# Setup phase re-pipelined by weight chunk and half, weight-product accumulators moved to other PSUM banks, and the last group's attend, normalise and store split per tile

A Trainium2 kernel in raw Bass, reviewed for correctness before it was run.

## The reference

~~~python
import numpy as np
import jax
import jax.numpy as jnp
def _softmax(x, axis=-1):
    return jax.nn.softmax(x, axis=axis)
def _gelu(x):
    return jax.nn.gelu(x, approximate=True)
def _silu(x):
    return jax.nn.silu(x)
def _sigmoid(x):
    return jax.nn.sigmoid(x)
def _layernorm(x, axis=-1, eps=1e-05):
    m = jnp.mean(x, axis=axis, keepdims=True)
    v = jnp.var(x, axis=axis, keepdims=True)
    return (x - m) / jnp.sqrt(v + eps)
def _scatter_add(tgt, idx, src, axis=0):
    return tgt.at[idx].add(src)
def _segment_sum(src, seg, n):
    return jax.ops.segment_sum(src, seg, n)
kernel_name = 'mk_adj_resnorm_d1_adj_r2_3b2b76'
def setup_inputs(seed: int=0):
    np.random.seed(seed)
    _w = jnp.asarray
    def _rec_inputs():
        import jax
        import jax.numpy as jnp
        _gk = jax.random.key(seed)
        x = -0.0002422 + 1 * jax.random.normal(jax.random.fold_in(_gk, 1), (128, 64, 512), jnp.float32)
        _a = jax.random.bernoulli(jax.random.fold_in(_gk, 2), 0.125, (128, 64, 64))
        _a = jnp.logical_or(_a, jnp.swapaxes(_a, -1, -2))
        _a = jnp.logical_or(_a, jnp.eye(64, dtype=bool))
        adj = _a.astype(jnp.int32)
        return (x, adj)
    x, adj = _rec_inputs()
    def _L0_gnn_setup():
        import jax, jax.numpy as jnp
        import numpy as np
        IN_DIM = 512
        OUT_DIM = 512
        BATCH = 128
        NUM_OBJS = 100
        key = jax.random.key(seed)
        k1, k2, k3, k4, k5 = jax.random.split(key, 5)
        stdv = 1.0 / np.sqrt(OUT_DIM)
        feature = jax.random.normal(k1, (BATCH, NUM_OBJS, IN_DIM), dtype=jnp.float32)
        graph = jax.random.randint(k2, (BATCH, NUM_OBJS, NUM_OBJS), 0, 2, dtype=jnp.int32)
        weight = jax.random.uniform(k3, (IN_DIM, OUT_DIM), dtype=jnp.float32, minval=-stdv, maxval=stdv)
        wq = jax.random.uniform(k4, (IN_DIM, OUT_DIM), dtype=jnp.float32, minval=-stdv, maxval=stdv)
        wk = jax.random.uniform(k5, (IN_DIM, OUT_DIM), dtype=jnp.float32, minval=-stdv, maxval=stdv)
        return {'feature': feature, 'graph': graph, 'weight': weight, 'wq': wq, 'wk': wk}
    _L0_gnn_all = _L0_gnn_setup()
    _L0_gnn_in = {k: v for k, v in _L0_gnn_all.items() if k in ('weight', 'wq', 'wk')}
    del _L0_gnn_all
    return {'x': x, 'adj': adj, 'L0_gnn_weight': _L0_gnn_in['weight'], 'L0_gnn_wq': _L0_gnn_in['wq'], 'L0_gnn_wk': _L0_gnn_in['wk']}
def reference(x, adj, L0_gnn_weight, L0_gnn_wq, L0_gnn_wk):
    import jax
    import jax.numpy as jnp
    def _L0_gnn_ref(feature, graph, weight, wq, wk):
        import jax, jax.numpy as jnp
        import numpy as np
        IN_DIM = 512
        OUT_DIM = 512
        BATCH = 128
        NUM_OBJS = 100
        output = jnp.einsum('bni,io->bno', feature, weight)
        q = jnp.einsum('bni,io->bno', feature, wq)
        k = jnp.einsum('bni,io->bno', feature, wk)
        alpha = jnp.einsum('bno,bmo->bnm', q, k)
        alpha = jnp.maximum(alpha, 0.0) * (graph != 0).astype(alpha.dtype)
        alpha = jax.nn.softmax(alpha, axis=1)
        return jnp.einsum('bnm,bmo->bno', alpha, output)
    x = _layernorm(x + _L0_gnn_ref(x, adj, L0_gnn_weight, L0_gnn_wq, L0_gnn_wk), axis=-1)
    return x
_drawn_inputs = setup_inputs
def setup_inputs(seed=0):
    import zlib
    import numpy as np
    out = dict(_drawn_inputs(seed))
    spreads = {}
    factors = {}
    for name, (base, spread) in spreads.items():
        noise = np.random.default_rng([zlib.crc32(name.encode()), seed]).standard_normal(out[name].shape)
        drawn = base * np.exp(spread * noise) if base else spread * noise
        out[name] = jnp.asarray(drawn.astype(out[name].dtype))
    for name, factor in factors.items():
        out[name] = (out[name] * factor).astype(out[name].dtype)
    return out
~~~

## The kernel before

This version passed the check below.

~~~python
from contextlib import ExitStack
import concourse.bass as bass
from concourse import mybir
ALU = mybir.AluOpType
ACT = mybir.ActivationFunctionType
AX_X = mybir.AxisListType.X
F32 = mybir.dt.float32
F32R = mybir.dt.float32r
I32 = mybir.dt.int32
P = 128
Q = 32
EPS = 1e-5
HIGH, LOW = 0, 1
def gnn_layer(nc: bass.Bass, x, adj, weight, wq, wk, out):
    B, N, D = x.shape
    C = D // P
    R = 4
    TB = P // N
    GB = R * TB
    ROWS = R * P
    G = B // GB
    H = C // 2
    assert D == 512 and N == 64 and B % (2 * GB) == 0 and ROWS == D and P // Q == C
    x_rows = x.rearrange("(g r b) n d -> g (b n) r d", r=R, b=TB)
    out_rows = out.rearrange("(g r b) n d -> g (b n) r d", r=R, b=TB)
    x_cols = x.rearrange("(g b) (k a) (q f) -> g q a (b k) f", b=GB, a=Q, f=P)
    wq_cols = wq.rearrange("(k a) (q f) -> q a k f", a=Q, f=P)
    wk_cols = wk.rearrange("(k a) (q f) -> q a k f", a=Q, f=P)
    w_rows = weight.rearrange("(q b e) d -> q e b d", q=C, e=Q)
    adj_blocks = adj.rearrange("(r t) (k a) (h c) -> t h k a r c", t=TB, a=Q, c=Q)
    with ExitStack() as ctx:
        def sb(name, shape, dt=F32):
            return ctx.enter_context(nc.sbuf_tensor(name, shape, dt))
        def sem(name):
            return ctx.enter_context(nc.semaphore(name))
        w_split = sb("w_split", [P, C, 2, D], F32R)
        m_split = sb("m_split", [P, C, 2, D], F32R)
        xT = sb("xT", [P, 2, C, 2, ROWS], F32R)
        zT = sb("zT", [P, C, 2, ROWS], F32R)
        v = sb("v", [P, R, 2, D], F32R)
        blocks = sb("blocks", [P, 2, R, P], F32R)
        x_sb = sb("x_sb", [P, 2, R, D])
        x_quads = sb("x_quads", [P, ROWS // Q, P])
        halfT = sb("halfT", [P, 2, H, ROWS])
        y = sb("y", [P, 2, R, D])
        w_raw = x_sb[:, 1]
        wk_quads = y[:, 0].rearrange("p r (s f) -> p (r s) f", f=P)
        wq_quads = y[:, 1].rearrange("p r (s f) -> p (r s) f", f=P)
        wkT, wqT = xT[:, 1], zT[:]
        adj_sb = sb("adj_sb", [P, G * R, N], I32)
        linked = sb("linked", [P, R, N])
        mask = sb("mask", [P, R, N])
        logits = sb("logits", [P, R, N])
        neg_max = sb("neg_max", [P, R])
        total = sb("total", [P, R])
        inverse = sb("inverse", [P, R])
        probs = sb("probs", [P, R, N])
        stats = sb("stats", [P, R, 6])
        moments = sb("moments", [P, R, 2])
        var_eps = sb("var_eps", [P, R])
        rstd = sb("rstd", [P, R])
        mean_rstd = sb("mean_rstd", [P, R])
        shift = sb("shift", [P, R])
        eps = sb("eps", [P, R])
        minus_half = sb("minus_half", [P, R])
        minus_one = sb("minus_one", [P, R])
        product = [ctx.enter_context(nc.psum_tensor(f"product{i}", [P, D], F32)) for i in range(4)]
        raw_logits = ctx.enter_context(nc.psum_tensor("raw_logits", [P, R, 2, P], F32))
        attended = [ctx.enter_context(nc.psum_tensor(f"attended{i}", [P, D], F32)) for i in range(2)]
        x_quads_loaded, wk_loaded, wq_loaded = sem("x_quads_loaded"), sem("wk_loaded"), sem("wq_loaded")
        w_loaded, adj_loaded = sem("w_loaded"), sem("adj_loaded")
        x_loaded = [sem("x_loaded0"), sem("x_loaded1")]
        stored = [sem("stored0"), sem("stored1")]
        blocks_cleared = sem("blocks_cleared")
        constants_ready = sem("constants_ready")
        turned = sem("turned")
        turned_high, turned_low = sem("turned_high"), sem("turned_low")
        w_high, w_low = sem("w_high"), sem("w_low")
        m_ready, m_high, m_low = sem("m_ready"), sem("m_high"), sem("m_low")
        z_ready, z_high, z_low = sem("z_ready"), sem("z_high"), sem("z_low")
        v_ready, v_high, v_low = sem("v_ready"), sem("v_high"), sem("v_low")
        logits_ready = sem("logits_ready")
        folded = sem("folded")
        compared, mask_ready, masked = sem("compared"), sem("mask_ready"), sem("masked")
        max_ready, shifted = sem("max_ready"), sem("shifted")
        exp_ready, total_ready, inverse_ready = sem("exp_ready"), sem("total_ready"), sem("inverse_ready")
        probs_ready = sem("probs_ready")
        blocks_high, blocks_low = sem("blocks_high"), sem("blocks_low")
        out_ready = sem("out_ready")
        residual_added = sem("residual_added")
        stats_ready, moments_ready = sem("stats_ready"), sem("moments_ready")
        var_ready, rstd_ready, mean_ready = sem("var_ready"), sem("rstd_ready"), sem("mean_ready")
        shift_ready = sem("shift_ready")
        normalised = sem("normalised")
        SETUP = [(x_quads[:], x_quads_loaded, xT[:, 0]), (wk_quads, wk_loaded, wkT), (wq_quads, wq_loaded, wqT)]
        def halves_before(g):
            return 2 * (len(SETUP) - 1) + 2 * g
        EARLY = 3
        def steps(engine, step):
            step(0, 0, 0, first=True)
            with engine.Fori(0, (G - 2) // 2) as i:
                step(2 * i + 1, i, 1)
                step(2 * i + 2, i + 1, 0)
            step(G - 1, (G - 1) // 2, 1, last=True)
        block = ctx.enter_context(nc.Block())
        @block.sync
        def _(sp):
            def load_quads(dst, src, loaded):
                for q in range(C):
                    sp.dma_start(dst[q * Q:(q + 1) * Q], src[q]).then_inc(loaded, 16)
            for slot in range(2):
                sp.sem_inc(stored[slot], 16)
            load_quads(x_quads[:], x_cols[0], x_quads_loaded)
            load_quads(w_raw, w_rows, w_loaded)
            load_quads(wk_quads, wk_cols, wk_loaded)
            load_quads(wq_quads, wq_cols, wq_loaded)
            for t in range(TB):
                for h in range(N // Q):
                    for k in range(N // Q):
                        sp.dma_start(adj_sb[(t * 2 + h) * Q:(t * 2 + h + 1) * Q, :, k * Q:(k + 1) * Q],
                                     adj_blocks[t, h, k]).then_inc(adj_loaded, 16)
            def store(g, slot):
                sp.wait_ge(normalised, R * (g + 1))
                sp.dma_start(out_rows[g], y[:, slot]).then_inc(stored[slot], 16)
            def step(g, half, slot, first=False, last=False):
                if not last:
                    sp.wait_ge(turned, 2 if first else halves_before(g) + 2)
                    load_quads(x_quads[:], x_cols[g + 1], x_quads_loaded)
                if slot == 1 and not first:
                    sp.wait_ge(w_low, 1)
                sp.dma_start(x_sb[:, slot], x_rows[g]).then_inc(x_loaded[slot], 16)
                if not first:
                    store(g - 1, 1 - slot)
            steps(sp, step)
            store(G - 1, 1)
            for slot in range(2):
                sp.wait_ge(stored[slot], 16 * (1 + G // 2))
        @block.tensor
        def _(pe):
            def split_product(bank, stationary, moving):
                for c in range(C):
                    for s, t in ((HIGH, HIGH), (HIGH, LOW), (LOW, HIGH)):
                        mm = nc.tensor.matmul(bank[:], stationary(c, s), moving(c, t),
                                              start=(c == 0 and s == t), stop=(c == C - 1 and s == LOW))
                return mm
            def z_chunk(slot, i):
                split_product(product[i], lambda c, s: m_split[:, c, s, i * P:(i + 1) * P],
                              lambda c, s: xT[:, slot, c, s, :]).then_inc(z_ready, 1)
            def v_tile(slot, r):
                split_product(product[r], lambda c, s: xT[:, slot, c, s, r * P:(r + 1) * P],
                              lambda c, s: w_split[:, c, s, :]).then_inc(v_ready, 1)
            def logits_of(g, slot):
                pe.wait_ge(z_low, C * g + C)
                for r in range(R):
                    rows = slice(r * P, (r + 1) * P)
                    for c in range(C):
                        nc.tensor.matmul(raw_logits[:, r], zT[:, c, HIGH, rows], xT[:, slot, c, :, rows],
                                         start=(c == 0), stop=False)
                        mm = nc.tensor.matmul(raw_logits[:, r, HIGH], zT[:, c, LOW, rows],
                                              xT[:, slot, c, HIGH, rows], start=False, stop=(c == C - 1))
                mm.then_inc(logits_ready, 1)
            def attend(g, r):
                if r == 0:
                    pe.wait_ge(v_low, R * g + R)
                    pe.wait_ge(blocks_high, 2 * g + 2)
                    pe.wait_ge(blocks_low, 2 * g + 2)
                if r >= 2:
                    pe.wait_ge(residual_added, R * g + r - 1)
                for s, t in ((HIGH, HIGH), (HIGH, LOW), (LOW, HIGH)):
                    mm = nc.tensor.matmul(attended[r % 2][:], blocks[:, s, r, :], v[:, r, t, :],
                                          start=(s == t), stop=(s == LOW))
                mm.then_inc(out_ready, 1)
            pe.wait_ge(w_low, 1)
            pe.wait_ge(turned_low, 2)
            for r in range(EARLY):
                v_tile(0, r)
            pe.wait_ge(turned_low, 2 * len(SETUP))
            for j in range(C):
                if j < EARLY:
                    pe.wait_ge(v_low, j + 1)
                split_product(product[j], lambda c, s: wkT[:, c, s, j * P:(j + 1) * P],
                              lambda c, s: wqT[:, c, s, :]).then_inc(m_ready, 1)
            pe.wait_ge(m_low, C)
            def step(g, half, slot, first=False, last=False):
                if not first:
                    pe.wait_ge(turned_low, halves_before(g) + 2)
                for i in range(C):
                    if not first:
                        pe.wait_ge(v_low, R * g - R + i + 1)
                    z_chunk(slot, i)
                    if not first and i in (1, 2):
                        attend(g - 1, 2 * i - 2)
                        attend(g - 1, 2 * i - 1)
                for r in range(EARLY if first else 0, R):
                    if r == (EARLY if first else 1):
                        logits_of(g, slot)
                    pe.wait_ge(z_low, C * g + r + 1)
                    v_tile(slot, r)
            steps(pe, step)
            for r in range(R):
                attend(G - 1, r)
        @block.scalar
        def _(act):
            def turn_high(u, h, dst):
                act.wait_ge(turned, u + 1)
                nc.scalar.copy(dst[:, h * H:(h + 1) * H, HIGH, :], halfT[:, h]).then_inc(turned_high, 1)
            def m_part(j):
                act.wait_ge(m_ready, j + 1)
                nc.scalar.copy(m_split[:, j, HIGH, :], product[j][:]).then_inc(m_high, 1)
            def z_part(g, i):
                act.wait_ge(z_ready, C * g + i + 1)
                nc.scalar.copy(zT[:, i, HIGH, :], product[i][:]).then_inc(z_high, 1)
            def v_part(g, r):
                act.wait_ge(v_ready, R * g + r + 1)
                nc.scalar.copy(v[:, r, HIGH, :], product[r][:]).then_inc(v_high, 1)
            def normalise(g, slot):
                act.wait_ge(shift_ready, g + 1)
                for r in range(R):
                    nc.scalar.activation(y[:, slot, r, :], y[:, slot, r, :], ACT.Identity, bias=shift[:, r:r + 1],
                                         scale=rstd[:, r:r + 1]).then_inc(normalised, 1)
            for h in range(2):
                turn_high(h, h, xT[:, 0])
            act.wait_ge(w_loaded, 16 * C)
            nc.scalar.copy(w_split[:, :, HIGH, :], w_raw).then_inc(w_high, 1)
            for u in range(2, 2 * len(SETUP)):
                turn_high(u, u % 2, SETUP[u // 2][2])
            for r in range(EARLY):
                v_part(0, r)
            for j in range(C):
                m_part(j)
            def step(g, half, slot, first=False, last=False):
                if not first:
                    act.wait_ge(logits_ready, g)
                    act.wait_ge(v_ready, R * g)
                for i in range(C):
                    z_part(g, i)
                    if not last and i in (1, 2):
                        turn_high(halves_before(g + 1) + i - 1, i - 1, xT[:, 1 - slot])
                if not first:
                    normalise(g - 1, 1 - slot)
                    act.wait_ge(out_ready, R * g)
                    v_part(g, 0)
                    v_part(g, 1)
                act.wait_ge(shifted, g + 1)
                nc.scalar.activation(logits[:], logits[:], ACT.Exp).then_inc(exp_ready, 1)
                if not first:
                    v_part(g, 2)
                else:
                    act.wait_ge(blocks_cleared, 1)
                act.wait_ge(probs_ready, g + 1)
                for t in range(TB):
                    nc.scalar.copy(blocks[t * N:(t + 1) * N, HIGH, :, t * N:(t + 1) * N],
                                   probs[t * N:(t + 1) * N]).then_inc(blocks_high, 1)
                v_part(g, 3)
            steps(act, step)
            normalise(G - 1, 1)
        @block.vector
        def _(dve):
            def turn(u, h, src):
                if u >= 2:
                    dve.wait_ge(turned_low, u - 1)
                nc.vector.transpose(halfT[:, h].rearrange("p b (k a) -> p b k a", a=Q),
                                    src.rearrange("p k (b c) -> p b k c", c=Q)[:, h * H:(h + 1) * H]).then_inc(turned, 1)
            def turn_weight(u, h, src):
                dve.wait_ge(turned_low, u - 1)
                for b in range(H):
                    last = nc.vector.transpose(halfT[:, h, b].rearrange("p (f q a) -> p q f a", q=C, a=Q),
                                               src.rearrange("p (q f) (b c) -> p b q f c", q=C, c=Q)[:, h * H + b])
                last.then_inc(turned, 1)
            def turn_low(u, h, dst):
                dve.wait_ge(turned_high, u + 1)
                dve.wait_ge(turned, u + 1)
                nc.vector.tensor_tensor(dst[:, h * H:(h + 1) * H, LOW, :], halfT[:, h],
                                        dst[:, h * H:(h + 1) * H, HIGH, :].bitcast(F32),
                                        ALU.subtract).then_inc(turned_low, 1)
            def low_part(split, bank):
                return nc.vector.tensor_tensor(split[:, LOW, :], bank[:], split[:, HIGH, :].bitcast(F32), ALU.subtract)
            def m_part(j):
                dve.wait_ge(m_high, j + 1)
                low_part(m_split[:, j], product[j]).then_inc(m_low, 1)
            def z_part(g, i):
                dve.wait_ge(z_high, C * g + i + 1)
                low_part(zT[:, i], product[i]).then_inc(z_low, 1)
            def v_part(g, r):
                dve.wait_ge(v_high, R * g + r + 1)
                low_part(v[:, r], product[r]).then_inc(v_low, 1)
            def residual(g, slot, r):
                dve.wait_ge(out_ready, R * g + r + 1)
                nc.vector.tensor_tensor(y[:, slot, r, :], attended[r % 2][:], x_sb[:, slot, r, :],
                                        ALU.add).then_inc(residual_added, 1)
                dve.wait_ge(residual_added, R * g + r + 1)
                nc.vector.bn_stats(stats[:, r, :], y[:, slot, r, :]).then_inc(stats_ready, 1)
            def aggregate():
                for r in range(R):
                    nc.vector.bn_aggr(moments[:, r, :], stats[:, r, :]).then_inc(moments_ready, 1)
            def make_mask(g):
                nc.vector.tensor_scalar(linked[:], adj_sb[:, bass.ts(g, R)], 0.0, None,
                                        ALU.not_equal).then_inc(compared, 1)
                dve.wait_ge(compared, g + 1)
                nc.vector.transpose(mask[:].rearrange("m r n -> m (r n)"),
                                    linked[:].rearrange("m r n -> m (r n)")).then_inc(mask_ready, 1)
            def fold_and_mask(g):
                dve.wait_ge(logits_ready, g + 1)
                for t in range(TB):
                    nc.vector.tensor_reduce(logits[t * N:(t + 1) * N],
                                            raw_logits[t * N:(t + 1) * N].rearrange("p r s n -> p r n s")
                                            [:, :, t * N:(t + 1) * N], AX_X, ALU.add).then_inc(folded, 1)
                dve.wait_ge(folded, 2 * g + 2)
                dve.wait_ge(mask_ready, g + 1)
                nc.vector.scalar_tensor_tensor(out=logits[:], in0=logits[:], scalar=0.0, in1=mask[:],
                                               op0=ALU.max, op1=ALU.mult).then_inc(masked, 1)
            def subtract_max(g):
                dve.wait_ge(masked, g + 1)
                nc.vector.tensor_reduce(neg_max[:], logits[:], AX_X, ALU.max, negate=True).then_inc(max_ready, 1)
                dve.wait_ge(max_ready, g + 1)
                nc.vector.tensor_tensor(logits[:], logits[:], neg_max[:].unsqueeze(2).broadcast_to([P, R, N]),
                                        ALU.add).then_inc(shifted, 1)
            def softmax(g, first):
                dve.wait_ge(exp_ready, g + 1)
                nc.vector.tensor_reduce(total[:], logits[:], AX_X, ALU.add).then_inc(total_ready, 1)
                dve.wait_ge(total_ready, g + 1)
                nc.vector.reciprocal(inverse[:], total[:]).then_inc(inverse_ready, 1)
                if not first:
                    dve.wait_ge(blocks_high, 2 * g)
                dve.wait_ge(inverse_ready, g + 1)
                nc.vector.tensor_tensor(probs[:], logits[:], inverse[:].unsqueeze(2).broadcast_to([P, R, N]),
                                        ALU.mult).then_inc(probs_ready, 1)
            def blocks_part(g):
                dve.wait_ge(probs_ready, g + 1)
                for t in range(TB):
                    dve.wait_ge(blocks_high, 2 * g + t + 1)
                    place = slice(t * N, (t + 1) * N)
                    nc.vector.tensor_tensor(blocks[place, LOW, :, place], probs[place],
                                            blocks[place, HIGH, :, place].bitcast(F32),
                                            ALU.subtract).then_inc(blocks_low, 1)
            dve.wait_ge(x_quads_loaded, 16 * C)
            for h in range(2):
                turn(h, h, x_quads[:])
            for h in range(2):
                turn_low(h, h, xT[:, 0])
            dve.wait_ge(w_high, 1)
            nc.vector.tensor_tensor(w_split[:, :, LOW, :], w_raw, w_split[:, :, HIGH, :].bitcast(F32),
                                    ALU.subtract).then_inc(w_low, 1)
            for n, (src, loaded, dst) in enumerate(SETUP[1:], 1):
                dve.wait_ge(loaded, 16 * C)
                for h in range(2):
                    turn_weight(2 * n + h, h, src)
                for h in range(2):
                    turn_low(2 * n + h, h, dst)
            for r in range(EARLY):
                v_part(0, r)
            for j in range(C):
                m_part(j)
            dve.wait_ge(adj_loaded, 16 * 8)
            def step(g, half, slot, first=False, last=False):
                u = halves_before(g + 1)
                z_part(g, 0)
                if not last:
                    dve.wait_ge(x_quads_loaded, 16 * C * (g + 2))
                    turn(u, 0, x_quads[:])
                z_part(g, 1)
                if not first:
                    dve.wait_ge(stored[1 - slot], 16 * (half + slot))
                    dve.wait_ge(x_loaded[1 - slot], 16 * (half + slot))
                    residual(g - 1, 1 - slot, 0)
                    residual(g - 1, 1 - slot, 1)
                if not last:
                    turn(u + 1, 1, x_quads[:])
                z_part(g, 2)
                if not first:
                    residual(g - 1, 1 - slot, 2)
                    residual(g - 1, 1 - slot, 3)
                    dve.wait_ge(stats_ready, R * g)
                z_part(g, 3)
                if not first:
                    aggregate()
                make_mask(g)
                if not first:
                    v_part(g, 0)
                fold_and_mask(g)
                subtract_max(g)
                if not first:
                    v_part(g, 1)
                softmax(g, first)
                if not first:
                    v_part(g, 2)
                blocks_part(g)
                v_part(g, 3)
            steps(dve, step)
            dve.wait_ge(stored[1], 16 * (G // 2))
            dve.wait_ge(x_loaded[1], 16 * (G // 2))
            for r in range(R):
                residual(G - 1, 1, r)
            dve.wait_ge(stats_ready, R * G)
            aggregate()
        @block.gpsimd
        def _(pool):
            for constant, value in ((eps, EPS), (minus_half, -0.5), (minus_one, -1.0)):
                nc.gpsimd.memset(constant[:], value).then_inc(constants_ready, 1)
            nc.gpsimd.memset(blocks[:].bitcast(F32), 0.0).then_inc(blocks_cleared, 1)
            pool.wait_ge(constants_ready, 3)
            def turn_low(u, h, slot):
                pool.wait_ge(turned_high, u + 1)
                nc.gpsimd.tensor_tensor(xT[:, slot, h * H:(h + 1) * H, LOW, :], halfT[:, h],
                                        xT[:, slot, h * H:(h + 1) * H, HIGH, :].bitcast(F32),
                                        ALU.subtract).then_inc(turned_low, 1)
            def scale_and_shift(g):
                pool.wait_ge(moments_ready, R * g + R)
                nc.gpsimd.tensor_tensor(var_eps[:], moments[:, :, 1], eps[:], ALU.add).then_inc(var_ready, 1)
                pool.wait_ge(var_ready, g + 1)
                pool.wait_ge(v_high, R * g + 1)
                nc.gpsimd.tensor_tensor(rstd[:], var_eps[:], minus_half[:], ALU.pow).then_inc(rstd_ready, 1)
                pool.wait_ge(rstd_ready, g + 1)
                nc.gpsimd.tensor_tensor(mean_rstd[:], moments[:, :, 0], rstd[:], ALU.mult).then_inc(mean_ready, 1)
                pool.wait_ge(mean_ready, g + 1)
                nc.gpsimd.tensor_tensor(shift[:], mean_rstd[:], minus_one[:], ALU.mult).then_inc(shift_ready, 1)
            def step(g, half, slot, first=False, last=False):
                if not last:
                    turn_low(halves_before(g + 1), 0, 1 - slot)
                    turn_low(halves_before(g + 1) + 1, 1, 1 - slot)
                if not first:
                    scale_and_shift(g - 1)
            steps(pool, step)
            scale_and_shift(G - 1)
_INS = ["x", "adj", "L0_gnn_weight", "L0_gnn_wq", "L0_gnn_wk"]
def kernel(**inputs):
    import numpy as _np
    import concourse.bacc as _bacc
    from concourse import mybir as _mybir
    from concourse.bass_utils import run_bass_kernel_spmd as _run
    nc = _bacc.Bacc("TRN2", target_bir_lowering=False, num_devices=1)
    arrays, args = {}, []
    for name in _INS:
        a = _np.ascontiguousarray(inputs[name])
        arrays[f"in_{name}"] = a
        args.append(nc.dram_tensor(f"in_{name}", a.shape, _mybir.dt.from_np(a.dtype), kind="ExternalInput").ap())
    result = nc.dram_tensor("out", inputs["x"].shape, _mybir.dt.from_np(_np.dtype("float32")),
                            kind="ExternalOutput").ap()
    gnn_layer(nc, *args, result)
    return _run(nc, [arrays], core_ids=[0]).results[0]["out"]
~~~

## The change

The change shortens the serial head and tail of the kernel. In the head, the value weight is split chunk by chunk, wk and wq are transposed half by half, and the weight product M accumulates half a contraction at a time in the PSUM banks of `raw_logits` and `attended`, so the early value tiles can keep the `product` banks. In the tail, each row tile of the last group flows separately through attend, residual, statistics, scale and shift, normalise and store. The steady-state loop keeps its schedule.

~~~diff
--- before.py
+++ after.py
@@ -91,12 +91,14 @@
         stats_ready, moments_ready = sem("stats_ready"), sem("moments_ready")
         var_ready, rstd_ready, mean_ready = sem("var_ready"), sem("rstd_ready"), sem("mean_ready")
         shift_ready = sem("shift_ready")
         normalised = sem("normalised")
-        SETUP = [(x_quads[:], x_quads_loaded, xT[:, 0]), (wk_quads, wk_loaded, wkT), (wq_quads, wq_loaded, wqT)]
+        WEIGHT_HALVES = ((0, wk_quads, wk_loaded, wkT), (0, wq_quads, wq_loaded, wqT),
+                         (1, wk_quads, wk_loaded, wkT), (1, wq_quads, wq_loaded, wqT))
         def halves_before(g):
-            return 2 * (len(SETUP) - 1) + 2 * g
-        EARLY = 3
+            return len(WEIGHT_HALVES) + 2 * g
+        m_banks = [raw_logits[:, 0:2].rearrange("p r s n -> p (r s n)"),
+                   raw_logits[:, 2:4].rearrange("p r s n -> p (r s n)"), attended[0][:], attended[1][:]]
         def steps(engine, step):
             step(0, 0, 0, first=True)
             with engine.Fori(0, (G - 2) // 2) as i:
                 step(2 * i + 1, i, 1)
@@ -126,29 +128,31 @@
                 if not last:
                     sp.wait_ge(turned, 2 if first else halves_before(g) + 2)
                     load_quads(x_quads[:], x_cols[g + 1], x_quads_loaded)
                 if slot == 1 and not first:
-                    sp.wait_ge(w_low, 1)
+                    sp.wait_ge(w_low, C)
                 sp.dma_start(x_sb[:, slot], x_rows[g]).then_inc(x_loaded[slot], 16)
                 if not first:
                     store(g - 1, 1 - slot)
             steps(sp, step)
-            store(G - 1, 1)
-            for slot in range(2):
-                sp.wait_ge(stored[slot], 16 * (1 + G // 2))
+            for r in range(R):
+                sp.wait_ge(normalised, R * (G - 1) + r + 1)
+                sp.dma_start(out_rows[G - 1, :, r], y[:, 1, r]).then_inc(stored[1], 16)
+            sp.wait_ge(stored[0], 16 * (1 + G // 2))
+            sp.wait_ge(stored[1], 16 * (G // 2 + R))
         @block.tensor
         def _(pe):
-            def split_product(bank, stationary, moving):
-                for c in range(C):
+            def split_product(bank, stationary, moving, chunks=range(C)):
+                for c in chunks:
                     for s, t in ((HIGH, HIGH), (HIGH, LOW), (LOW, HIGH)):
-                        mm = nc.tensor.matmul(bank[:], stationary(c, s), moving(c, t),
+                        mm = nc.tensor.matmul(bank, stationary(c, s), moving(c, t),
                                               start=(c == 0 and s == t), stop=(c == C - 1 and s == LOW))
                 return mm
             def z_chunk(slot, i):
-                split_product(product[i], lambda c, s: m_split[:, c, s, i * P:(i + 1) * P],
+                split_product(product[i][:], lambda c, s: m_split[:, c, s, i * P:(i + 1) * P],
                               lambda c, s: xT[:, slot, c, s, :]).then_inc(z_ready, 1)
             def v_tile(slot, r):
-                split_product(product[r], lambda c, s: xT[:, slot, c, s, r * P:(r + 1) * P],
+                split_product(product[r][:], lambda c, s: xT[:, slot, c, s, r * P:(r + 1) * P],
                               lambda c, s: w_split[:, c, s, :]).then_inc(v_ready, 1)
             def logits_of(g, slot):
                 pe.wait_ge(z_low, C * g + C)
                 for r in range(R):
@@ -158,90 +162,108 @@
                                          start=(c == 0), stop=False)
                         mm = nc.tensor.matmul(raw_logits[:, r, HIGH], zT[:, c, LOW, rows],
                                               xT[:, slot, c, HIGH, rows], start=False, stop=(c == C - 1))
                 mm.then_inc(logits_ready, 1)
-            def attend(g, r):
+            def attend(g, r, tail=False):
+                if r == 0 or tail:
+                    pe.wait_ge(v_low, R * g + (r + 1 if tail else R))
                 if r == 0:
-                    pe.wait_ge(v_low, R * g + R)
                     pe.wait_ge(blocks_high, 2 * g + 2)
                     pe.wait_ge(blocks_low, 2 * g + 2)
                 if r >= 2:
                     pe.wait_ge(residual_added, R * g + r - 1)
                 for s, t in ((HIGH, HIGH), (HIGH, LOW), (LOW, HIGH)):
                     mm = nc.tensor.matmul(attended[r % 2][:], blocks[:, s, r, :], v[:, r, t, :],
                                           start=(s == t), stop=(s == LOW))
                 mm.then_inc(out_ready, 1)
-            pe.wait_ge(w_low, 1)
-            pe.wait_ge(turned_low, 2)
-            for r in range(EARLY):
-                v_tile(0, r)
-            pe.wait_ge(turned_low, 2 * len(SETUP))
-            for j in range(C):
-                if j < EARLY:
-                    pe.wait_ge(v_low, j + 1)
-                split_product(product[j], lambda c, s: wkT[:, c, s, j * P:(j + 1) * P],
-                              lambda c, s: wqT[:, c, s, :]).then_inc(m_ready, 1)
+            for c in range(C):
+                pe.wait_ge(turned_low, c // H + 1)
+                pe.wait_ge(w_low, c + 1)
+                mm = split_product(product[0][:], lambda c, s: xT[:, 0, c, s, 0:P],
+                                   lambda c, s: w_split[:, c, s, :], chunks=[c])
+            mm.then_inc(v_ready, 1)
+            v_tile(0, 1)
+            for h in range(2):
+                pe.wait_ge(turned_low, 4 + 2 * h)
+                for j in range(C):
+                    mm = split_product(m_banks[j], lambda c, s: wkT[:, c, s, j * P:(j + 1) * P],
+                                       lambda c, s: wqT[:, c, s, :], chunks=range(h * H, (h + 1) * H))
+                    if h == 1:
+                        mm.then_inc(m_ready, 1)
+            v_tile(0, 2)
+            pe.wait_ge(v_low, 2)
             pe.wait_ge(m_low, C)
             def step(g, half, slot, first=False, last=False):
                 if not first:
                     pe.wait_ge(turned_low, halves_before(g) + 2)
                 for i in range(C):
                     if not first:
                         pe.wait_ge(v_low, R * g - R + i + 1)
+                    elif i == 2:
+                        pe.wait_ge(v_low, 3)
                     z_chunk(slot, i)
                     if not first and i in (1, 2):
                         attend(g - 1, 2 * i - 2)
                         attend(g - 1, 2 * i - 1)
-                for r in range(EARLY if first else 0, R):
-                    if r == (EARLY if first else 1):
-                        logits_of(g, slot)
+                for r in range(3 if first else 0, R):
                     pe.wait_ge(z_low, C * g + r + 1)
                     v_tile(slot, r)
+                    if r == (3 if first else 0):
+                        logits_of(g, slot)
             steps(pe, step)
             for r in range(R):
-                attend(G - 1, r)
+                attend(G - 1, r, tail=True)
         @block.scalar
         def _(act):
-            def turn_high(u, h, dst):
+            def turn_high(u, s, h, dst):
                 act.wait_ge(turned, u + 1)
-                nc.scalar.copy(dst[:, h * H:(h + 1) * H, HIGH, :], halfT[:, h]).then_inc(turned_high, 1)
+                nc.scalar.copy(dst[:, h * H:(h + 1) * H, HIGH, :], halfT[:, s]).then_inc(turned_high, 1)
+            def w_part(c):
+                nc.scalar.copy(w_split[:, c, HIGH, :], w_raw[:, c, :]).then_inc(w_high, 1)
             def m_part(j):
                 act.wait_ge(m_ready, j + 1)
-                nc.scalar.copy(m_split[:, j, HIGH, :], product[j][:]).then_inc(m_high, 1)
+                nc.scalar.copy(m_split[:, j, HIGH, :], m_banks[j]).then_inc(m_high, 1)
             def z_part(g, i):
                 act.wait_ge(z_ready, C * g + i + 1)
                 nc.scalar.copy(zT[:, i, HIGH, :], product[i][:]).then_inc(z_high, 1)
             def v_part(g, r):
                 act.wait_ge(v_ready, R * g + r + 1)
                 nc.scalar.copy(v[:, r, HIGH, :], product[r][:]).then_inc(v_high, 1)
+            def normalise_tile(slot, r):
+                nc.scalar.activation(y[:, slot, r, :], y[:, slot, r, :], ACT.Identity, bias=shift[:, r:r + 1],
+                                     scale=rstd[:, r:r + 1]).then_inc(normalised, 1)
             def normalise(g, slot):
                 act.wait_ge(shift_ready, g + 1)
                 for r in range(R):
-                    nc.scalar.activation(y[:, slot, r, :], y[:, slot, r, :], ACT.Identity, bias=shift[:, r:r + 1],
-                                         scale=rstd[:, r:r + 1]).then_inc(normalised, 1)
-            for h in range(2):
-                turn_high(h, h, xT[:, 0])
+                    normalise_tile(slot, r)
+            turn_high(0, 0, 0, xT[:, 0])
             act.wait_ge(w_loaded, 16 * C)
-            nc.scalar.copy(w_split[:, :, HIGH, :], w_raw).then_inc(w_high, 1)
-            for u in range(2, 2 * len(SETUP)):
-                turn_high(u, u % 2, SETUP[u // 2][2])
-            for r in range(EARLY):
-                v_part(0, r)
+            w_part(0)
+            turn_high(1, 1, 1, xT[:, 0])
+            for c in range(1, C):
+                w_part(c)
+            for u, (h, _, _, dst) in enumerate(WEIGHT_HALVES, 2):
+                turn_high(u, u % 2, h, dst)
+            v_part(0, 0)
+            v_part(0, 1)
             for j in range(C):
                 m_part(j)
+            v_part(0, 2)
             def step(g, half, slot, first=False, last=False):
                 if not first:
                     act.wait_ge(logits_ready, g)
                     act.wait_ge(v_ready, R * g)
                 for i in range(C):
                     z_part(g, i)
                     if not last and i in (1, 2):
-                        turn_high(halves_before(g + 1) + i - 1, i - 1, xT[:, 1 - slot])
+                        turn_high(halves_before(g + 1) + i - 1, i - 1, i - 1, xT[:, 1 - slot])
                 if not first:
                     normalise(g - 1, 1 - slot)
                     act.wait_ge(out_ready, R * g)
                     v_part(g, 0)
                     v_part(g, 1)
+                else:
+                    v_part(g, 3)
                 act.wait_ge(shifted, g + 1)
                 nc.scalar.activation(logits[:], logits[:], ACT.Exp).then_inc(exp_ready, 1)
                 if not first:
                     v_part(g, 2)
@@ -250,49 +272,55 @@
                 act.wait_ge(probs_ready, g + 1)
                 for t in range(TB):
                     nc.scalar.copy(blocks[t * N:(t + 1) * N, HIGH, :, t * N:(t + 1) * N],
                                    probs[t * N:(t + 1) * N]).then_inc(blocks_high, 1)
-                v_part(g, 3)
+                if not first:
+                    v_part(g, 3)
             steps(act, step)
-            normalise(G - 1, 1)
+            for r in range(R):
+                act.wait_ge(shift_ready, G + r)
+                normalise_tile(1, r)
         @block.vector
         def _(dve):
             def turn(u, h, src):
                 if u >= 2:
                     dve.wait_ge(turned_low, u - 1)
                 nc.vector.transpose(halfT[:, h].rearrange("p b (k a) -> p b k a", a=Q),
                                     src.rearrange("p k (b c) -> p b k c", c=Q)[:, h * H:(h + 1) * H]).then_inc(turned, 1)
-            def turn_weight(u, h, src):
+            def turn_weight(u, s, h, src):
                 dve.wait_ge(turned_low, u - 1)
                 for b in range(H):
-                    last = nc.vector.transpose(halfT[:, h, b].rearrange("p (f q a) -> p q f a", q=C, a=Q),
+                    last = nc.vector.transpose(halfT[:, s, b].rearrange("p (f q a) -> p q f a", q=C, a=Q),
                                                src.rearrange("p (q f) (b c) -> p b q f c", q=C, c=Q)[:, h * H + b])
                 last.then_inc(turned, 1)
-            def turn_low(u, h, dst):
+            def turn_low(u, s, h, dst):
                 dve.wait_ge(turned_high, u + 1)
                 dve.wait_ge(turned, u + 1)
-                nc.vector.tensor_tensor(dst[:, h * H:(h + 1) * H, LOW, :], halfT[:, h],
+                nc.vector.tensor_tensor(dst[:, h * H:(h + 1) * H, LOW, :], halfT[:, s],
                                         dst[:, h * H:(h + 1) * H, HIGH, :].bitcast(F32),
                                         ALU.subtract).then_inc(turned_low, 1)
-            def low_part(split, bank):
-                return nc.vector.tensor_tensor(split[:, LOW, :], bank[:], split[:, HIGH, :].bitcast(F32), ALU.subtract)
+            def low_part(split, whole):
+                return nc.vector.tensor_tensor(split[:, LOW, :], whole, split[:, HIGH, :].bitcast(F32), ALU.subtract)
             def m_part(j):
                 dve.wait_ge(m_high, j + 1)
-                low_part(m_split[:, j], product[j]).then_inc(m_low, 1)
+                low_part(m_split[:, j], m_banks[j]).then_inc(m_low, 1)
+            def w_part(c):
+                dve.wait_ge(w_high, c + 1)
+                low_part(w_split[:, c], w_raw[:, c, :]).then_inc(w_low, 1)
             def z_part(g, i):
                 dve.wait_ge(z_high, C * g + i + 1)
-                low_part(zT[:, i], product[i]).then_inc(z_low, 1)
+                low_part(zT[:, i], product[i][:]).then_inc(z_low, 1)
             def v_part(g, r):
                 dve.wait_ge(v_high, R * g + r + 1)
-                low_part(v[:, r], product[r]).then_inc(v_low, 1)
+                low_part(v[:, r], product[r][:]).then_inc(v_low, 1)
             def residual(g, slot, r):
                 dve.wait_ge(out_ready, R * g + r + 1)
                 nc.vector.tensor_tensor(y[:, slot, r, :], attended[r % 2][:], x_sb[:, slot, r, :],
                                         ALU.add).then_inc(residual_added, 1)
                 dve.wait_ge(residual_added, R * g + r + 1)
                 nc.vector.bn_stats(stats[:, r, :], y[:, slot, r, :]).then_inc(stats_ready, 1)
-            def aggregate():
-                for r in range(R):
+            def aggregate(tiles):
+                for r in tiles:
                     nc.vector.bn_aggr(moments[:, r, :], stats[:, r, :]).then_inc(moments_ready, 1)
             def make_mask(g):
                 nc.vector.tensor_scalar(linked[:], adj_sb[:, bass.ts(g, R)], 0.0, None,
                                         ALU.not_equal).then_inc(compared, 1)
@@ -335,23 +363,25 @@
                                             ALU.subtract).then_inc(blocks_low, 1)
             dve.wait_ge(x_quads_loaded, 16 * C)
             for h in range(2):
                 turn(h, h, x_quads[:])
+            turn_low(0, 0, 0, xT[:, 0])
+            w_part(0)
+            turn_low(1, 1, 1, xT[:, 0])
+            for c in range(1, C):
+                w_part(c)
             for h in range(2):
-                turn_low(h, h, xT[:, 0])
-            dve.wait_ge(w_high, 1)
-            nc.vector.tensor_tensor(w_split[:, :, LOW, :], w_raw, w_split[:, :, HIGH, :].bitcast(F32),
-                                    ALU.subtract).then_inc(w_low, 1)
-            for n, (src, loaded, dst) in enumerate(SETUP[1:], 1):
-                dve.wait_ge(loaded, 16 * C)
-                for h in range(2):
-                    turn_weight(2 * n + h, h, src)
-                for h in range(2):
-                    turn_low(2 * n + h, h, dst)
-            for r in range(EARLY):
-                v_part(0, r)
+                pair = list(enumerate(WEIGHT_HALVES, 2))[2 * h:2 * h + 2]
+                for u, (_, src, loaded, _) in pair:
+                    dve.wait_ge(loaded, 16 * C)
+                    turn_weight(u, u % 2, h, src)
+                for u, (_, _, _, dst) in pair:
+                    turn_low(u, u % 2, h, dst)
+            v_part(0, 0)
+            v_part(0, 1)
             for j in range(C):
                 m_part(j)
+            v_part(0, 2)
             dve.wait_ge(adj_loaded, 16 * 8)
             def step(g, half, slot, first=False, last=False):
                 u = halves_before(g + 1)
                 z_part(g, 0)
@@ -372,28 +402,28 @@
                     residual(g - 1, 1 - slot, 3)
                     dve.wait_ge(stats_ready, R * g)
                 z_part(g, 3)
                 if not first:
-                    aggregate()
+                    aggregate(range(R))
                 make_mask(g)
-                if not first:
-                    v_part(g, 0)
+                v_part(g, 3 if first else 0)
                 fold_and_mask(g)
                 subtract_max(g)
                 if not first:
                     v_part(g, 1)
                 softmax(g, first)
                 if not first:
                     v_part(g, 2)
                 blocks_part(g)
-                v_part(g, 3)
+                if not first:
+                    v_part(g, 3)
             steps(dve, step)
             dve.wait_ge(stored[1], 16 * (G // 2))
             dve.wait_ge(x_loaded[1], 16 * (G // 2))
             for r in range(R):
                 residual(G - 1, 1, r)
-            dve.wait_ge(stats_ready, R * G)
-            aggregate()
+                dve.wait_ge(stats_ready, R * (G - 1) + r + 1)
+                aggregate([r])
         @block.gpsimd
         def _(pool):
             for constant, value in ((eps, EPS), (minus_half, -0.5), (minus_one, -1.0)):
                 nc.gpsimd.memset(constant[:], value).then_inc(constants_ready, 1)
@@ -403,26 +433,33 @@
                 pool.wait_ge(turned_high, u + 1)
                 nc.gpsimd.tensor_tensor(xT[:, slot, h * H:(h + 1) * H, LOW, :], halfT[:, h],
                                         xT[:, slot, h * H:(h + 1) * H, HIGH, :].bitcast(F32),
                                         ALU.subtract).then_inc(turned_low, 1)
-            def scale_and_shift(g):
-                pool.wait_ge(moments_ready, R * g + R)
-                nc.gpsimd.tensor_tensor(var_eps[:], moments[:, :, 1], eps[:], ALU.add).then_inc(var_ready, 1)
-                pool.wait_ge(var_ready, g + 1)
-                pool.wait_ge(v_high, R * g + 1)
-                nc.gpsimd.tensor_tensor(rstd[:], var_eps[:], minus_half[:], ALU.pow).then_inc(rstd_ready, 1)
-                pool.wait_ge(rstd_ready, g + 1)
-                nc.gpsimd.tensor_tensor(mean_rstd[:], moments[:, :, 0], rstd[:], ALU.mult).then_inc(mean_ready, 1)
-                pool.wait_ge(mean_ready, g + 1)
-                nc.gpsimd.tensor_tensor(shift[:], mean_rstd[:], minus_one[:], ALU.mult).then_inc(shift_ready, 1)
+            def scale_and_shift(n, tiles):
+                nc.gpsimd.tensor_tensor(var_eps[:, tiles], moments[:, tiles, 1], eps[:, tiles], ALU.add).then_inc(var_ready, 1)
+                pool.wait_ge(var_ready, n)
+                nc.gpsimd.tensor_tensor(rstd[:, tiles], var_eps[:, tiles], minus_half[:, tiles],
+                                        ALU.pow).then_inc(rstd_ready, 1)
+                pool.wait_ge(rstd_ready, n)
+                nc.gpsimd.tensor_tensor(mean_rstd[:, tiles], moments[:, tiles, 0], rstd[:, tiles],
+                                        ALU.mult).then_inc(mean_ready, 1)
+                pool.wait_ge(mean_ready, n)
+                nc.gpsimd.tensor_tensor(shift[:, tiles], mean_rstd[:, tiles], minus_one[:, tiles],
+                                        ALU.mult).then_inc(shift_ready, 1)
             def step(g, half, slot, first=False, last=False):
                 if not last:
                     turn_low(halves_before(g + 1), 0, 1 - slot)
                     turn_low(halves_before(g + 1) + 1, 1, 1 - slot)
                 if not first:
-                    scale_and_shift(g - 1)
+                    pool.wait_ge(moments_ready, R * g)
+                    pool.wait_ge(v_high, R * g - R + 1)
+                    scale_and_shift(g, slice(0, R))
             steps(pool, step)
-            scale_and_shift(G - 1)
+            for r in range(R):
+                pool.wait_ge(moments_ready, R * (G - 1) + r + 1)
+                if r == 0:
+                    pool.wait_ge(v_high, R * (G - 1) + 1)
+                scale_and_shift(G + r, slice(r, r + 1))
 _INS = ["x", "adj", "L0_gnn_weight", "L0_gnn_wq", "L0_gnn_wk"]
 def kernel(**inputs):
     import numpy as _np
     import concourse.bacc as _bacc
~~~

## The check

The check is the build for the chip, then a run in the instruction-level simulator with its race detector on. The run must end, and the outputs must be finite and agree with the reference within bounds. The ways it can end:

A. it passes
B. a data race: two accesses to the same memory (SBUF, PSUM or DRAM) that nothing orders, a PSUM bank conflict among them
C. a semaphore race: a wait that different increments can meet, or an increment or clear that is not ordered with a wait and can change what the wait sees
D. deadlock or hang: instructions wait on each other for ever, whether the build finds the cycle, the simulator stops, or the run times out
E. NaN or inf turns up in an output or on the way
F. wrong values: finite, but they differ from the reference by more than the check allows
G. a read of memory that was never written or still holds another tile's data, or an access out of bounds
H. the build refuses the kernel: no space, an operand or instruction that the hardware rules do not allow, or a check of the builder such as low-precision accumulation
I. the chip stops the program with an error

## The review, before the run

Constants: C=R=4, H=2, G=16. `halves_before(g)` is still 4+2g.

**M in borrowed banks (least trusted).** `raw_logits` is 4 KiB per partition. It follows four one-bank `product` tensors, so `raw_logits[:, 0:2]` and `[:, 2:4]` are one bank each, and the two `attended` tensors complete the eight.
- Four accumulation groups stay open between h=0 and h=1, each in its own bank. The Trainium skill's PSUM page says a start clears written bits only in its own bank, so no group damages another. `start` fires only at c==0 and `stop` only at c==3.
- Reuse by `logits_of(0)` and `attend(0, …)` follows `pe.wait_ge(m_low, C)`, after both the ACT and DVE reads.

**`product` banks at setup.** v tiles 0, 1 and 2 use `product[0..2]`.
- z chunks 0 and 1 follow `pe.wait_ge(v_low, 2)`. Chunk 2 follows `pe.wait_ge(v_low, 3)`. `product[3]` is fresh.
- `v_tile(0, 3)` waits for z_low 4.
- In step 1, `z_chunk(1, 0)` has a v_low wait that is already met. `logits_of(0)` made PE wait for z_low 4 earlier, so the z reads of `product[0..2]` are finished. `product[3]` waits for v_low 4.

**Transposed halves.** u=2..5 are wk0, wq0, wk1, wq1 in `halfT` slots 0, 1, 0, 1.
- `turn_weight` waits for turned_low ≥ u-1, which is the low part of u-2 in the same slot. That low part already waited for ACT's read.
- PE's turned_low thresholds are 1 and 2 for x and 4 and 6 for the weight halves. They match the DVE order.
- PE reads chunks 0–1 while ACT and DVE write chunks 2–3, which are disjoint.
- `wkT` (`xT[:, 1]`) and `wqT` (`zT`) are overwritten only after ACT passes m_ready 4 in `m_part`.

**Value weight.** w_high and w_low each reach 4. PE waits for `c + 1`. The reload of `x_sb[:, 1]` waits for `w_low, C`, after the last DVE read and hence the last ACT read.

**Setup deadlock.** ACT runs high0, w0, high1, w1–3, high2–5, v0, v1, M, v2. DVE uses a compatible order, and PE issues v0, v1, M, v2. No wait points backwards. In step 0, `v_tile(0, 3)` now precedes the logits, matching ACT and DVE, which both take v part 3 before they wait on the softmax chain.

**Pool counts.** Steps 1..15 use n=g, leaving var, rstd, mean and shift counts at 15. The tail uses 16..19, and ACT waits for `G + r`.
- moments_ready is 60 after the loop, then 61..64.
- `rstd` and `shift` reuse is guarded by v_high 4(g-1)+1, and by 61 in the tail. ACT's `v_part(g-1, 0)` follows `normalise(g-2)`.
- DVE's tail writes to `moments` follow its v_high wait in step 15. That wait is behind `normalise(14)` and shift_ready 15, so Pool's old reads are done.
- Tail columns are disjoint by r: Pool may write `shift[:, r+1]` while ACT reads `shift[:, r]`.

**Tail attend.** v_low needs 61+r, and DVE increments it in order. At r=0, blocks_low 32 places PE after `residual(14, 3)`, so both attended banks are free. For r≥2, residual_added 61 and 62 guard reuse.

**Tail statistics.** stats_ready is 60 before the tail, and each `aggregate([r])` waits for 61+r. The explicit wait matters because the Trainium skill's VectorE page says the drain does not make a same-engine read-after-write safe.

**Stores.** normalised waits are 61..64.
- stored[0] ends at 16+8·16=144, which equals `16 * (1 + G // 2)`.
- stored[1] ends at 16+7·16+4·16=192, which equals `16 * (G // 2 + R)`.
- The four final DMAs share stored[1], but the final wait needs all of them. DVE's earlier wait for 128 precedes them causally.
- `out_rows[G - 1, :, r]` and `y[:, 1, r]` are both [128, 512] and disjoint across r.

**Shapes and names.** All callers of `split_product` and `low_part` now pass access patterns. No `SETUP` or `EARLY` remains. The rearranges merge contiguous dimensions. The `lambda c, s` parameters shadow the loop variable harmlessly.

**Numerics.** Each M bank keeps its order of 12 products. Layernorm is the same arithmetic on one column at a time.

The remaining doubt is whether the tools accept several open accumulation groups across banks and adjacent-column concurrency. Every access is disjoint or ordered by a quoted wait.

A 0.89, B 0.04, C 0.01, D 0.02, E 0.005, F 0.015, G 0.005, H 0.01, I 0.005

Forecast: A

## The result

The version passed the check.

## Why

The result is one pass. The ordering below is counted from the code. Every slip named is not run.

**Weight product split over two halves.** Each `m_banks[j]` receives chunks 0–1 at h=0 and chunks 2–3 at h=1, so four accumulation groups are open together. `product` takes four PSUM banks, `raw_logits` (4 KiB per partition) two and `attended` two, so each group owns a whole bank. `start=(c == 0 and s == t)` fires once per group. A start condition tied to the first chunk of each call would begin again at h=1 and lose the first half of the sum. Later use of these banks by `logits_of` and `attend` comes after `pe.wait_ge(m_low, C)`, which follows DVE's last read and, through m_high, ACT's.

**`product[2]` in the first step.** `v_tile(0, 2)` is issued after the weight product, and both ACT and DVE run `v_part(0, 2)` after all their M parts. So m_low 4 says nothing about that tile. The order comes from `elif i == 2:` with `pe.wait_ge(v_low, 3)`. Without it, z chunk 2 could overwrite the bank while the tile is still being read.

**Second use of the z banks.** In step 1 the v_low waits for chunks 0–2 ask for 1, 2 and 3, which are old values. They do not protect those banks from the pending z reads of step 0. PE has already passed `pe.wait_ge(z_low, C * g + r + 1)` with g=0 and r=3, that is z_low 4, and this closes the gap. Chunk 3 waits for v_low 4.

**Transposes by half.** u=2..5 alternate between the two `halfT` slots. `dve.wait_ge(turned_low, u - 1)` asks for the low part of u-2, the previous user of the slot. PE waits for 4 and then 6, the counts after both weights' first and second halves. The order of `WEIGHT_HALVES` therefore matters: with wk's two halves first, count 4 would leave wq unready for h=0. The raw wk in `y[:, 0]` is now needed longer, but the first writer of `y` after the loads is `residual` on DVE, which comes after `dve.wait_ge(turned, u + 1)` in DVE's own `turn_low` has covered the transposes that read the raw weights.

**Exit per tile.** With G=16, the loop leaves var, rstd, mean and shift counts at 15 and moments at 60. The tail uses n=16..19 and moments 61..64, and ACT waits for `G + r`, that is 16..19. A fixed `G` there would let ACT read columns 1–3 before Pool wrote them. Pool's first tail pass also waits for v_high 61, which ACT raises after `normalise(14, …)`, the last reader of the old `rstd` and `shift`. DVE's tail writes to `moments` come after its own wait for the same count, and ACT reached that count only after shift_ready 15.

**Last attend.** v_low 61..64 orders `v` tile by tile. blocks_low 32 at r=0 puts PE behind the residuals of group 14, so both `attended` banks are free. residual_added 61 and 62 free them again for r=2 and r=3.

**Stores.** stored[1] is 128 before the tail (one credit and seven stores) and 192 after four more, which equals `16 * (G // 2 + R)`. The old target of 144 could have been met while part of the output was still in flight.

**Not settled.** The evidence does not show the error margin, nor whether the head and tail became shorter. No run leaves out any single wait, so it is not shown which of them the detector would miss.

## On a chip

Nothing shown ran on a chip, so timing, any gain and the chip's rounding of the float32r products and of `ALU.pow` stay open. The Trainium skill's PSUM page says two engines on one bank and quadrant at the same time raise an error on the chip; in the code the weight product's hand-overs of each borrowed bank, from PE to ACT to DVE and back to PE, are ordered by m_ready, m_high and m_low, so no collision is expected there.

## The review in hindsight

The forecast of A was right. The deciding step was not the bank count alone but the remark that step 1's `z_chunk(1, 0)` "has a v_low wait that is already met", followed by the search for the z_low 4 wait that does the work. A reader who only matched waits to buffers could have stopped at the v_low line and either trusted it or called a race.

Counting the tail with real numbers (15, 60, 128, 192) was equally useful, since several semaphores there change from one increment per group to one per tile.

There is a real gap. The section on transposed halves checks `halfT` and the destinations, but not the sources. `wk_quads` and `wq_quads` live in `y` and are now read over a longer stretch. This is safe because DVE, the first later writer through `residual`, has by then passed `dve.wait_ge(turned, u + 1)` in `turn_low` for the last weight halves, but the review does not say so, and its closing claim that "Every access is disjoint or ordered by a quoted wait" is a little wider than what it quoted.

## What to carry to other kernels

When setup work is interleaved with the first trips of a pipeline, check which waits of those trips are already met by setup increments, and find the other line that then orders the buffer. When an accumulation is split in time, check that no two open groups that both use start share a PSUM bank and quadrant, and that start fires only on a group's first product. When a tail goes from per-group to per-tile, recount every semaphore from its value after the loop, including the final DMA wait.
